# A change to a kernel

A Trainium2 kernel in raw Bass. Each change is traced through the code before it is run; then its result is given, and at the end why.

## The inputs

From the reference program:

~~~python
kernel_name = 'mk_perceiver_d2_seqx_r2_5f44da'
~~~

The reference program's inputs, by name, type and shape:

~~~text
x: float32 [1, 256, 512]
ctx_1024: float32 [1, 25088, 512]
L0_xattn_W: float32 [512, 1024]
L0_xattn_b: float32 [512]
L0_attn_Wqkv: float32 [1536, 512]
L0_attn_bqkv: float32 [1536]
L0_attn_Wo: float32 [512, 512]
L0_attn_bo: float32 [512]
L0_ffn_gate_w: float32 [16, 512]
L0_ffn_gate_bias: float32 [16]
L0_ffn_w1: float32 [16, 384, 512]
L0_ffn_w2: float32 [16, 512, 384]
L0_ffn_w3: float32 [16, 384, 512]
L0_ffn_ws1: float32 [384, 512]
L0_ffn_ws2: float32 [512, 384]
L0_ffn_ws3: float32 [384, 512]
L1_xattn_Wq: float32 [512, 512]
L1_xattn_bq: float32 [512]
L1_xattn_Wk: float32 [512, 512]
L1_xattn_bk: float32 [512]
L1_xattn_Wv: float32 [512, 512]
L1_xattn_bv: float32 [512]
L1_xattn_Wo: float32 [512, 512]
L1_xattn_bo: float32 [512]
L1_attn_w_qkv: float32 [512, 1536]
L1_attn_b_qkv: float32 [1536]
L1_attn_w_o: float32 [512, 512]
L1_attn_b_o: float32 [512]
L1_ffn_gate_w: float32 [512, 8]
L1_ffn_gate_b: float32 [8]
L1_ffn_w1: float32 [8, 512, 2048]
L1_ffn_b1: float32 [8, 2048]
L1_ffn_w2: float32 [8, 2048, 512]
L1_ffn_b2: float32 [8, 512]
L1_ffn_ln_g: float32 [512]
L1_ffn_ln_b: float32 [512]
~~~

## The kernel

This version passes the check below. Parts that the changes do not touch are left out, as marked.

~~~python
from contextlib import ExitStack
import numpy as np
import concourse.bass as bass
from concourse import mybir
P = 128
F32 = mybir.dt.float32
F32R = mybir.dt.float32r
ALU = mybir.AluOpType
ACT = mybir.ActivationFunctionType
AX = mybir.AxisListType
D = 512
NC = 4
# ... lines 13 to 21 left out
SCALE = float(1.0 / np.sqrt(np.float32(32.0)))
NEG = -1.0e30
C_L0Q, C_L0K, C_L1XQ, C_L1XK, C_L1AQ, C_L1AK = 0, 4, 8, 12, 16, 20
# ... lines 25 to 34 stand in the diff
AHEAD = 2
V_FIRST = 9
# ... lines 37 to 40 left out
PASSES = ((0, 0), (0, 1), (1, 0))
# ... lines 42 to 47 left out
wkv_hi wv_dve wv_pool wk_pool sums early_hi early_lo early_mm early_out p1_mm x_bias mean_rhs mean_mm x_mean
bq_scaled qk_mm qk_out av_mm av_out x_abias sc_mm sc_max sc_exp sc_rcp scaled turn_mm turn_dve turn_act amix_mm amix_out ao_mm x_attn
f0_xs f0_xs_act f0_hi f0_lo f0_plo f0_up f0_silu f0_mul f0_hhi f0_hlo f0_dn f0_acc gate_mm gate_sig gate_comb
ctx_hi ctx_lo kp_mm k_hi k_lo kr_out kr_hi kr_lo q_mm q_out q_split vp_mm v_out s_mm s_max s_exp s_rcp vs mix_mm ot xo_mm x_xo x_xbias
f1_xs f1_xs_act f1_hi f1_lo f1_plo f1_up f1_gelu f1_hhi f1_hlo f1_dn f1_acc g1_mm g1_sub g1_exp g1_comb g1_turn g1_pt b2_mm b2_out f1_half x_lnb y_out
""".split()
# ... lines 54 to 64 stand in the diff
    def __init__(self, sem):
        self.sem, self.n = sem, 0
    def up(self, by=1):
        self.n += by
        return by
class Waits:
    def __init__(self, e, sems):
        self.e, self.sems, self.passed = e, sems, {}
    def wait_ge(self, name, value):
        name, before = COUNTED_ON.get(name, (name, 0))
        value += before
        if self.passed.get(name, 0) < value:
            self.passed[name] = value
            self.e.wait_ge(self.sems[name], value)
# ... lines 79 to 118 left out
def lo0(x, m):
    return ("f0_plo", m + 1) if x == 0 and m < 2 else ("f0_lo", 3 * x + m - 1)
# ... lines 121 to 135 stand in the diff
        def sb(name, shape, dt=F32, over=None):
            return (over or ctx).enter_context(nc.sbuf_tensor(name, shape, dt))
        X = sb("X", [P, 2, D])
        XT = sb("XT", [P, NC, 256])
        BI = sb("BI", [P, 4, D])
        BC = sb("BC", [P, 24])
        ident = sb("ident", [P, P])
# ... lines 143 to 150 left out
        small = sb("small", [P, 1024])
        PB = ctx.enter_context(nc.psum_tensor("PB", [P, 8, 512], F32))
        vscr = nc.dram_tensor("v_scr", (2 * NST, P, D), F32, kind="Internal").ap()
        def bank(b, o=0, n=512):
            return PB[:, b, o:o + n]
# ... lines 156 to 194 left out
        RW = sb("RW", [P, 3, 4096], over=ctx)
        WSA = sb("WSA", [P, 2, 2, 2048], F32R)
        AL = sb("AL", [P, 12288], over=life)
        life.close()
        WSB = sb("WSB", [P, 2, 2, 2048], F32R)
# ... lines 200 to 203 left out
        MS = sb("MS", [P, 1024])
# ... lines 205 to 207 left out
        XG = sb("XG", [P, 2, 2, NC, 256], F32R)
        PM = sb("PM", [P, 2, 2, 256], F32R)
# ... lines 210 to 221 stand in the diff
        VR = RAW[:, :, :].rearrange("p r f -> p (r f)").rearrange("p (r n) -> p r n", r=6)
        VKEPT = WF[:, 1].rearrange("p m f -> p (m f)").rearrange("p (r n) -> p r n", r=len(KEPT))
        def v_place(r):
            return VKEPT[:, r - KEPT.start] if r in KEPT else VR[:, ring_place(r) % 6]
        sums = small[:, 0:4 * NG]
        csum = small[:, 400:404]
        w0 = W0[:, :].rearrange("p (m c n) -> p m c n", m=2, c=NC)
        SBC = AR[:, 10240:10752].rearrange("p (c i) -> p c i", c=NC)
        class Attention:
            def __init__(self, u, W, A, PT, cq, ck, rv, ro, d_w, mask, blocks, roll):
                NB = len(blocks)
                self.u, self.cq, self.ck, self.rv, self.ro, self.d_w = u, cq, ck, rv, ro, d_w
# ... lines 234 to 269 left out
        WS1 = (WSA, WSB)
        lng, lnb = LN[:, 0], LN[:, 1]
        b2 = MS[0:8, 0:512]
        b1 = MS[:, 512:640]
# ... lines 274 to 276 left out
        comb1 = small[:, 80:96].rearrange("p (i n) -> p i n", i=2)
        lg1, rk1, t81 = (small[:, o:o + 16] for o in (112, 128, 144))
        US = XT[:, :, :].rearrange("p (r b) i -> p r (b i)", r=2)
        HFX = HF1[:, :, :].rearrange("p (r b) i -> p r (b i)", r=2)
        HSX = HS1[:, :, :, :].rearrange("p (r b) h i -> p r (b h i)", r=2).rearrange("p r (h f) -> p r h f", h=2)
# ... lines 282 to 286 left out
        def sync_program(e):
# ... lines 288 to 392 left out
            def load_piece(n):
                if n >= 3:
                    w.wait_ge(*lo1(n - 3, 0))
                e.dma_start(RW[:, n % 3, 0:2048], a["l1f"][n][:, 0:2048]).then_inc(S[f"d_p{n % 3}"], 16)
                if n >= 3:
# ... lines 398 to 423 stand in the diff
            e.dma_start(WL, a["l1a"]).then_inc(S["d_wl"], 16)
            load_piece(0)
            w.wait_ge("av_mm", 4)
            load_piece(1)
            e.dma_start(LN[:, :, :], a["lngb"].unsqueeze(0).to_broadcast([P, 2, D])).then_inc(S["d_ln"], 16)
            e.dma_start(b2, a["b2"]).then_inc(S["d_b2"], 16)
            e.dma_start(MS[:, 512:680], a["l1g"]).then_inc(S["d_b1"], 16)
# ... lines 431 to 451 stand in the diff
            w.wait_ge("d_out", 32)
        def tensor_program(e):
            w = Waits(e, S)
            def idle_products(n, b):
                for _ in range(n):
                    e.matmul(bank(b, 0, 128), ident[:, :], ident[:, :], start=True, stop=True)
            def turn_x(u, b=0, idle=(0, 0), ib=5):
                w.wait_ge("const", 1)
                for i in range(2):
                    idle_products(idle[i], ib)
                    w.wait_ge("ln_xn", 2 * u + i + 1)
                    for c in range(NC):
                        m = e.transpose(bank(b + c // 2, 256 * (c % 2) + 128 * i, 128),
                                        xns[u][:, i, 128 * c:128 * c + 128], ident[:, :])
# ... lines 466 to 471 left out
            def early_v(r, parts):
# ... lines 473 to 476 left out
                for z in parts:
                    xh, wh = PASSES[z]
# ... lines 479 to 658 left out
            def project_k(u, kb=4, steps=range(3 * NC)):
                q, ch = u // 4, u % 4
                w.wait_ge("ctx_lo", 2 * q + 2)
                for n in steps:
                    z, c = n // NC, n % NC
                    wh, xh = PASSES[z]
# ... lines 665 to 668 left out
            def project_v(n, part, cs=range(NC)):
# ... lines 670 to 679 left out
                xh, wh = PASSES[part]
# ... lines 681 to 780 left out
            def up1(n):
# ... lines 782 to 787 left out
                for z, (wh, xh) in enumerate(UP_PASSES):
                    if wh:
                        w.wait_ge(*lo1(pc, 0))
                    if xh:
                        w.wait_ge("f1_xs", 3)
                    w1 = WS1[pc % 2][:, 0, wh, :].rearrange("p (c n) -> p c n", c=NC)
                    for c in range(NC):
                        m = e.matmul(bank(n % 4, 0, 256), w1[:, c, 128 * f:128 * f + 128], XS1[:, xh, c, :],
                                     start=(z == 0 and c == 0), stop=(z == 2 and c == 3))
                m.then_inc(S["f1_up"], 1)
            def down1(n, i):
# ... lines 799 to 801 left out
                w.wait_ge(*lo1(pc, 1))
                for z, (hh, wh) in enumerate(PASSES):
                    w2 = WS1[pc % 2][:, 1, wh, :].rearrange("p (f n) -> p f n", f=4)
                    m = e.matmul(bank(4 + 2 * (x % 2) + i), HS1[:, n % 4, hh, 128 * i:128 * i + 128], w2[:, f, :],
                                 start=(fc == 0 and z == 0), stop=(fc == 15 and z == 2))
# ... lines 807 to 817 stand in the diff
                e.matmul(bank(7, 16, 8), ones, rk1[:, 0:8], start=True, stop=False)
                e.matmul(bank(7, 16, 8), ones, rk1[:, 8:16], start=False, stop=True).then_inc(S["r_mm"], 1)
            def gather(p, h, cc, b):
# ... lines 821 to 846 stand in the diff
                    m = e.matmul(bank(b, 256, 1), PM[:, p % 2, i, z].bitcast(F32), CWT[:, i, s:s + 1],
# ... lines 848 to 891 stand in the diff
            def scatter(s):
                w.wait_ge("pt_out", s + 1)
                if s == 0:
                    w.wait_ge("f1_acc", 2)
                for i in range(2):
                    for h in range(2):
                        w.wait_ge(("y_hi", "y_lo")[h], s + 1)
                        t = e.matmul(bank(4 + i), PTS[:, s % 2, 128 * i:128 * i + 128], YS[:, h, :],
                                     start=(s == 0 and h == 0), stop=(s == SLOTS - 1 and h == 1))
                    if i:
                        t.then_inc(S["y_sc"], 1)
                    elif s == SLOTS - 1:
                        t.then_inc(S["f1_half"], 1)
            for n in range(16):
# ... lines 906 to 913 left out
                    m.then_inc(S["g1_mm"], 1)
# ... lines 915 to 922 stand in the diff
                if n == 4:
                    w.wait_ge("g1_comb", 1)
# ... lines 925 to 932 stand in the diff
            for m in range(NQ + 3):
                if m < NQ:
# ... lines 935 to 949 stand in the diff
                elif m - 2 < NQ:
                    down(m - 2)
        def scalar_program(e):
            w = Waits(e, S)
            def move_xt(u):
                w.wait_ge("turned", 2 * u + 2)
                e.activation(XT[:, 2:4, :], bank(1).rearrange("p (c i) -> p c i", c=2), ACT.Copy).then_inc(S["xt_act"], 1)
            w.wait_ge("d_wkv", 16)
            for c in range(NC):
                z = slice(512 * c, 512 * c + 512)
                e.activation(WKV[:, 2, c, :], wraw[:, z], ACT.Copy).then_inc(S["wkv_hi"], 1)
# ... lines 961 to 1063 left out
            def k_hi(u):
                w.wait_ge("kp_mm", u + 1)
                e.activation(KHL[:, u // 2, 0, u % 2, :], bank(KBANK[u]), ACT.Identity,
                             bias=BC[:, C_L1XK + u:C_L1XK + u + 1]).then_inc(S["k_hi"], 1)
            def exps(k, half):
# ... lines 1069 to 1072 left out
                for s in (2 * half, 2 * half + 1):
                    m = e.activation(EE[:, b, s, :], bank(2 * (k % 2) + half, 256 * (s % 2), 256), ACT.Exp,
                                     bias=nm[:, b, s:s + 1], accum_out=su[:, b, s:s + 1])
# ... lines 1076 to 1086 left out
            def split1(n, h):
                src = RW[:, n % 3, 2048 * h:2048 * h + 2048]
                w.wait_ge(f"d_w{n % 3}" if h else f"d_p{n % 3}", 16 * (n // 3 + 1))
                if n >= 2:
                    w.wait_ge("f1_dn" if h else "f1_up", 4 * (n - 2) + 4)
                for p in range(2):
                    z = slice(1024 * p, 1024 * p + 1024)
                    e.activation(WS1[n % 2][:, h, 0, z], src[:, z], ACT.Copy).then_inc(S["f1_hi"], 1)
            def gelu(n):
                w.wait_ge("f1_up", n + 1)
                if n >= 4:
                    w.wait_ge("f1_hlo", n - 3)
                e.activation(HF1[:, n % 4, :], bank(n % 4, 0, 256), ACT.Gelu,
                             bias=b1[:, n:n + 1]).then_inc(S["f1_gelu"], 1)
# ... lines 1101 to 1104 left out
            e.activation(d[:, :, 0:256 - o], s[:, :, o:256], ACT.Copy).then_inc(S["xt_act"], 1)
            e.activation(d[:, :, 256 - o:256], s[:, :, 0:o], ACT.Copy).then_inc(S["xt_act"], 1)
# ... lines 1107 to 1143 stand in the diff
                    w.wait_ge("g1_sub", 1)
                    e.activation(t81, t81, ACT.Exp).then_inc(S["g1_exp"], 1)
                if n // 4 + 1 < NPC and n % 4 in (1, 2):
                    split1(n // 4 + 1, n % 4 - 1)
# ... lines 1148 to 1161 stand in the diff
            def moments(src, i):
                e.bn_stats(st[:, i, :], src[:, i, :]).then_inc(seq.sem, seq.up())
# ... lines 1164 to 1166 left out
                e.tensor_scalar(rstd[:, i:i + 1], mv[:, i, 1:2], 1e-5, None, ALU.add).then_inc(S["ln_var"], 1)
            def normalised(u, i):
                w.wait_ge("ln_rstd", 2 * u + i + 1)
                e.tensor_scalar(xns[u][:, i, :], X[:, i, :], mv[:, i, 0:1], rstd[:, i:i + 1],
                                ALU.subtract, ALU.mult).then_inc(S["ln_xn"], 1)
# ... lines 1172 to 1180 left out
            def early_out(r):
# ... lines 1182 to 1185 left out
                e.tensor_tensor(v_place(r), bank(5 + r % 3), BI[:, BSLOT[R_XV], :], ALU.add).then_inc(S["early_out"], 1)
            for n in range(NPAIR):
                w.wait_ge(f"d_c{n % 4}", 16 * (n // 4 + 1))
                e.tensor_reduce(
                    sums[:, 8 * n:8 * n + 8], AR[:, 2048 * (n % 4):2048 * (n % 4) + 2048].rearrange("p (g f) -> p g f", f=GT),
                    axis=AX.X, op=ALU.add).then_inc(S["sums"], 1)
# ... lines 1192 to 1224 left out
            def attention(A):
# ... lines 1226 to 1238 left out
                def maxima(c):
# ... lines 1240 to 1244 left out
                    for i in range(2):
                        z0, nz = A.rng[i][0], len(A.rng[i])
                        e.tensor_reduce(nm_a[:, c, :, i], A.SM[:, c, :, 128 * z0:128 * (z0 + nz)],
                                        axis=AX.X, op=ALU.max, negate=True).then_inc(S["sc_max"], 1)
# ... lines 1249 to 1329 left out
                e.tensor_tensor(HF[:, 1, k, :], HF[:, 0, k, :], bank(k, 256, 256), ALU.mult).then_inc(S["f0_mul"], 1)
# ... lines 1331 to 1333 left out
                e.tensor_copy(HS[:, x % 2, k, 0, :], HF[:, 1, k, :]).then_inc(S["f0_hhi"], 1)
# ... lines 1335 to 1447 left out
            def maxima(k, half):
                w.wait_ge("s_mm", 2 * k + half + 1)
                e.tensor_reduce(
                    nm[:, k % RING, 2 * half:2 * half + 2], bank(2 * (k % 2) + half).rearrange("p (s i) -> p s i", s=2),
                    axis=AX.X, op=ALU.max, negate=True).then_inc(S["s_max"], 1)
# ... lines 1453 to 1536 left out
            def logits_less_max():
                w.wait_ge("g1_mm", 1)
                w.wait_ge("d_b1", 16)
                e.tensor_tensor(l3, b3, gbb.unsqueeze(1).to_broadcast([P, 2, 8]), ALU.add).then_inc(seq.sem, seq.up())
                e.wait_ge(seq.sem, seq.n)
                e.tensor_scalar(lg1, lg1, 1.0 / 0.9, None, ALU.mult).then_inc(seq.sem, seq.up())
                e.wait_ge(seq.sem, seq.n)
                e.tensor_reduce(mxv, l3, axis=AX.X, op=ALU.max).then_inc(seq.sem, seq.up())
                e.wait_ge(seq.sem, seq.n)
                e.tensor_tensor(t3, l3, mxv.unsqueeze(2).to_broadcast([P, 2, 8]), ALU.subtract).then_inc(S["g1_sub"], 1)
            def kept_and_combined():
# ... lines 1548 to 1551 left out
                e.tensor_tensor(t81, t81, rk1, ALU.mult).then_inc(seq.sem, seq.up())
                e.wait_ge(seq.sem, seq.n)
                e.tensor_reduce(sv, t3, axis=AX.X, op=ALU.add).then_inc(seq.sem, seq.up())
                e.wait_ge(seq.sem, seq.n)
# ... lines 1556 to 1597 stand in the diff
                    for i in range(2):
# ... lines 1599 to 1637 stand in the diff
                e.tensor_scalar(YS[:, 0, :], bank(6 + s % 2), WC[:, s:s + 1], None, ALU.mult).then_inc(S["y_hi"], 1)
                w.wait_ge("y_hi", s + 1)
                e.scalar_tensor_tensor(out=YS[:, 1, :], in0=bank(6 + s % 2), scalar=WC[:, s:s + 1], in1=YS[:, 0, :].bitcast(F32),
                                       op0=ALU.mult, op1=ALU.subtract).then_inc(S["y_lo"], 1)
            for n in range(16):
# ... lines 1643 to 1645 left out
                if n == 2:
# ... lines 1647 to 1671 stand in the diff
                    rest_up(0)
            for m in range(NQ + 3):
# ... lines 1674 to 1698 stand in the diff
                else:
                    w.wait_ge("f1_half", 1)
                w.wait_ge("f1_acc", 2)
                e.tensor_tensor(ACC[:, i, :], ACC[:, i, :], bank(4 + i), ALU.add).then_inc(S["f1_acc"], 1)
            def y(i):
                w.wait_ge("ln_rstd", 13 + i)
                e.scalar_tensor_tensor(out=ACC[:, i, :], in0=ACC[:, i, :], scalar=mv[:, i, 0:1], in1=lng,
                                       op0=ALU.subtract, op1=ALU.mult).then_inc(seq.sem, seq.up())
                e.wait_ge(seq.sem, seq.n)
                w.wait_ge("x_lnb", i + 1)
                e.scalar_tensor_tensor(out=X[:, i, :], in0=ACC[:, i, :], scalar=rstd[:, i:i + 1], in1=X[:, i, :],
                                       op0=ALU.mult, op1=ALU.add).then_inc(S["y_out"], 1)
# ... lines 1711 to 1716 left out
        def gpsimd_program(e):
# ... lines 1718 to 1755 left out
                    e.tensor_tensor(d[1], src, d[0].bitcast(F32), ALU.subtract).then_inc(S["early_lo"], 1)
# ... lines 1757 to 1863 left out
            for n in range(16):
                w.wait_ge("f1_hhi", n + 1)
                e.tensor_tensor(HS1[:, n % 4, 1, :], HF1[:, n % 4, :], HS1[:, n % 4, 0, :].bitcast(F32),
                                ALU.subtract).then_inc(S["f1_hlo"], 1)
                if n in (5, 6):
# ... lines 1869 to 1881 stand in the diff
        @block.sync
        def _(e):
# ... lines 1884 to 1896 left out
def layout(inp):
# ... lines 1898 to 1911 left out
    w1 = np.concatenate([f["L0_ffn_w1"], f["L0_ffn_ws1"][None]])
    w2 = np.concatenate([f["L0_ffn_w2"], f["L0_ffn_ws2"][None]])
    w3 = np.concatenate([f["L0_ffn_w3"], f["L0_ffn_ws3"][None]])
    l0f = np.stack([flat(rows(w1[e].T), rows(w3[e].T), rows(w2[e].T)) for e in range(17)])
    l1f = []
# ... lines 1917 to 1950 left out
~~~

## The check

Each version is built for the chip and then run in the instruction-level simulator with its race detector on. The run must end, and the outputs must be finite and agree with the reference within bounds. A version can fail by a data race, a semaphore race, a deadlock, NaN or inf, wrong values, a read of memory that it has not written, or a refusal by the build. The simulator fills memory that was never written with NaN and refuses most reads of bytes that still belong to an earlier tile. The race detector takes semaphore waits and drains, with what follows from them, as order. Queue order serves between TensorE's matmuls and transposes, except in the row-tile case below; on another engine it does not order a compute instruction's write after an earlier compute instruction's read, whatever the distance. It also counts as data races, when nothing orders them, two engines on one PSUM bank and 32-partition quadrant, reads included; two matmuls from different row tiles of one tiling mode into one bank and quadrant; and two Pool instructions in which different Q7 cores both read or both write the same 16 partitions, the cores being counted from each operand's start partition. A wait on an engine's compute instruction covers its earlier compute instructions. Most reads of SBUF or PSUM bytes last written under another tensor's name are refused, padding included.

## Change 1, to the kernel above

~~~diff
--- before.py
+++ after.py
@@ -25,10 +25,24 @@
 R_L0X, R_L0V, R_L0O, R_XV, R_XO, R_AV, R_AO = range(7)
 BSLOT = [0, 1, 2, 3, 0, 1, 2]
 NPC = 4
+EXPERTS = 7
+SLOTS_OF = ((0, 1), (2,), (3, 4), (5,), (6, 7), (8,), (9,))
 SLOTS = 10
-OWN = 7
-NQ = 4 * SLOTS
+SEQ = [(s, x, q) for x in range(EXPERTS) for q in range(4) for s in SLOTS_OF[x]]
+NQ = len(SEQ)
+PIECES = 4 * EXPERTS
 PAIRS = SLOTS // 2
+PIECE_LAST = [max(m for m in range(NQ) if SEQ[m][1:] == (n // 4, n % 4)) for n in range(PIECES)]
+SLOT_FIRST = [min(m for m in range(NQ) if SEQ[m][0] == s) for s in range(SLOTS)]
+SLOT_LAST = [max(m for m in range(NQ) if SEQ[m][0] == s) for s in range(SLOTS)]
+GATHER = {SLOT_FIRST[2 * p] - 5 + z: (p, z // 2, z % 2) for p in range(1, PAIRS) for z in range(4)}
+PLACE = {SLOT_FIRST[2 * p] - 6: p for p in range(1, PAIRS)}
+TURN_PLACE = {SLOT_LAST[s] - 1: s for s in range(SLOTS)}
+RESULT = {SLOT_LAST[s] + 3: s for s in range(SLOTS)}
+CAST_UP = {PIECE_LAST[n - 2]: n for n in range(2, PIECES)}
+CAST_UP[-1] = 1
+CAST_DOWN = {PIECE_LAST[n - 2] + 3: n for n in range(2, PIECES)}
+CAST_DOWN.update({1: 0, 2: 1})
 LATE_V = {753: [(128, 0)], 755: [(128, 1)], 757: [(128, 2)], 761: [(129, 0)], 763: [(129, 1)], 765: [(129, 2)], 767: [(130, 0)], 768: [(130, 1)], 769: [(130, 2)], 771: [(131, 0)], 773: [(131, 1)], 775: [(131, 2)]}
 TURN_BANK = (4, 5, 0, 1)
 TURN_ACT = (0, 1, 9, 11, 13, 15)
@@ -54,11 +68,11 @@
 COUNTED_ON = {
     "d_w0": ("d_c1", 192), "d_w1": ("d_c2", 192), "d_w2": ("d_c3", 192), "d_b1o": ("d_g0", 16),
     "r_const": ("wv_pool", 1), "r_mm": ("p1_mm", 2), "r_tab": ("mean_rhs", 1), "r_place": ("wv_dve", 3),
-    "xt_hi": ("wkv_hi", 8), "xt_lo": ("f0_plo", 2), "ga_mm": ("gate_mm", 1), "ga_out": ("f0_acc", 34),
+    "r_cum": ("f0_acc", 34), "xt_hi": ("wkv_hi", 8), "xt_lo": ("f0_plo", 2), "ga_mm": ("gate_mm", 1), "ga_out": ("gate_sig", 1),
     "pt_mm": ("mean_mm", 1), "pt_out": ("x_mean", 2), "s1_hi": ("f0_hi", 51), "s1_lo": ("f0_lo", 49),
-    "s2_hi": ("f0_silu", 51), "s2_lo": ("f0_mul", 51), "s2_plo": ("f0_hlo", 51), "u_mm": ("f0_up", 51),
-    "u_out": ("f0_xs", 3), "t_mm": ("early_mm", 64), "h_gelu": ("f0_xs_act", 1), "h_hi": ("f0_hhi", 51),
-    "h_lo": ("early_lo", 32), "h_dn": ("f0_dn", 34), "y_hi": ("gate_comb", 1), "y_lo": ("early_out", 64),
+    "s2_hi": ("f0_silu", 51), "s2_lo": ("f0_mul", 51), "u_mm": ("f0_up", 51),
+    "u_out": ("early_hi", 32), "t_mm": ("early_mm", 64), "h_gelu": ("f0_xs_act", 1), "h_hi": ("f0_hhi", 51),
+    "h_lo": ("f0_xs", 3), "h_dn": ("f0_dn", 34), "y_hi": ("gate_comb", 1), "y_lo": ("early_out", 64),
     "y_sc": ("q_mm", 4),
 }
 class Tally:
@@ -121,15 +135,13 @@
 def lo1(n, h):
     return ("f1_plo", 2 * h + 2) if n == 0 else ("f1_lo", 4 * (n - 1) + 2 * h + 2)
 def before_up(m):
-    return ("f1_gelu", 13 + m) if m < 2 else ("u_out", m - 1)
+    return ("u_out", m) if m else ("f1_gelu", 13)
 def before_turn(m):
-    return ("f1_gelu", 15 + m) if m < 2 else ("h_gelu", m - 1)
+    return ("h_gelu", m) if m else ("f1_gelu", 14)
 def before_gelu(m):
     return ("f1_hlo", 14 + 2 * m) if m < 2 else ("h_lo", m - 1)
 def down_done(m):
     return ("f1_dn", 16 + 2 * m + 2) if m < 0 else ("h_dn", m + 1)
-def gathered(s):
-    return 4 + 2 * min(s, 2 * PAIRS - 2)
 def build(nc, a):
     ctx = ExitStack()
     with ctx:
@@ -210,12 +222,13 @@
         PTS = sb("PTS", [P, 2, 256], F32R)
         YS = sb("YS", [P, 2, D], F32R)
         KON = sb("KON", [P, 256])
+        CUM = sb("CUM", [P, 24])
         IO1 = sb("IO1", [P, P])
         RQ = sb("RQ", [P, 2, SLOTS])
         CWT = sb("CWT", [P, 2, SLOTS])
         WC = sb("WC", [P, SLOTS])
-        B1O = sb("B1O", [P, SLOTS - OWN, 16])
-        EI = sb("EI", [P, SLOTS - OWN], mybir.dt.int32)
+        B1O = sb("B1O", [P, EXPERTS, 16])
+        EI = sb("EI", [P, EXPERTS], mybir.dt.int32)
         S = {name: ctx.enter_context(nc.semaphore(name)) for name in SEMAPHORES}
         S.update((name, S[held]) for name, (held, _) in COUNTED_ON.items())
         wraw = WF[:, 0].rearrange("p m f -> p (m f)")[:, 0:2048]
@@ -398,26 +411,23 @@
                     w.wait_ge(*lo1(n - 3, 1))
                 e.dma_start(RW[:, n % 3, 2048:4096], a["l1f"][n][:, 2048:4096]).then_inc(S[f"d_w{n % 3}"], 16)
             expert = []
-            def slot_weights(m, h):
-                z = slice(2048 * h, 2048 * h + 2048)
-                if m // 4 < OWN:
-                    return a["l1f"][4 + m][:, z]
-                return a["l1f"][bass.ds(expert[m // 4 - OWN] * 4 + m % 4, 1), :, z].rearrange("o p f -> (o p) f")
-            def load_up(m):
-                n = 4 + m
-                if m < 3:
-                    w.wait_ge(*lo1(n - 3, 0))
+            def slot_weights(n, h):
+                return a["l1f"][bass.ds(expert[n // 4] * 4 + n % 4, 1), :, 2048 * h:2048 * h + 2048].rearrange("o p f -> (o p) f")
+            def load_up(n):
+                if n % 4 == 0:
+                    expert.append(e.value_load(EI[0:1, n // 4:n // 4 + 1], min_val=0, max_val=7))
+                    e.dma_start(B1O[:, n // 4, :], a["l1g"][:, bass.ds(expert[n // 4] * 16, 16)]).then_inc(S["d_b1o"], 16)
+                if n < 3:
+                    w.wait_ge(*lo1(n + 1, 0))
                 else:
-                    w.wait_ge("s1_lo", 2 * (m - 3) + 2)
-                e.dma_start(RW[:, n % 3, 0:2048], slot_weights(m, 0)).then_inc(S[f"d_p{n % 3}"], 16)
-            def load_down(m):
-                n = 4 + m
-                if m < 3:
-                    w.wait_ge(*lo1(n - 3, 1))
+                    w.wait_ge("s1_lo", 2 * (n - 3) + 2)
+                e.dma_start(RW[:, (4 + n) % 3, 0:2048], slot_weights(n, 0)).then_inc(S[f"d_p{(4 + n) % 3}"], 16)
+            def load_down(n):
+                if n < 3:
+                    w.wait_ge(*lo1(n + 1, 1))
                 else:
-                    w.wait_ge("s2_lo", m - 2)
-                    w.wait_ge("s2_plo", m - 2)
-                e.dma_start(RW[:, n % 3, 2048:4096], slot_weights(m, 1)).then_inc(S[f"d_w{n % 3}"], 16)
+                    w.wait_ge("s2_lo", 2 * (n - 3) + 2)
+                e.dma_start(RW[:, (4 + n) % 3, 2048:4096], slot_weights(n, 1)).then_inc(S[f"d_w{(4 + n) % 3}"], 16)
             w.wait_ge("d_s1", 256 * NPAIR)
             e.dma_start(WO[:, :, :], a["l1x"][:, 2048:4096].rearrange("p (c n) -> p c n", c=NC)).then_inc(S["d_wo"], 16)
             w.wait_ge("vp_mm", v_count(NT - 1))
@@ -431,21 +441,16 @@
             w.wait_ge("ao_mm", 4)
             load_piece(2)
             load_piece(3)
+            w.wait_ge("r_tab", 1)
             load_up(0)
             load_up(1)
             load_down(0)
+            load_down(1)
             load_up(2)
-            load_down(1)
-            load_up(3)
-            for m in range(NQ - 2):
-                if m + 4 == 4 * OWN:
-                    w.wait_ge("r_tab", 1)
-                    for o in range(SLOTS - OWN):
-                        expert.append(e.value_load(EI[0:1, o:o + 1], min_val=0, max_val=7))
-                        e.dma_start(B1O[:, o, :], a["l1g"][:, bass.ds(expert[o] * 16, 16)]).then_inc(S["d_b1o"], 16)
-                if m + 4 < NQ:
-                    load_up(m + 4)
-                load_down(m + 2)
+            for n in range(3, PIECES):
+                load_up(n)
+                load_down(n - 1)
+            load_down(PIECES - 1)
             for i in range(2):
                 w.wait_ge("y_out", i + 1)
                 e.dma_start(a["out"][:, i, :], X[:, i, :]).then_inc(S["d_out"], 16)
@@ -807,11 +812,10 @@
                 if i:
                     m.then_inc(S["f1_dn"], 1)
             def route():
-                w.wait_ge("b2_out", 2)
                 w.wait_ge("g1_comb", 1)
                 w.wait_ge("r_const", 1)
                 upto, ones = KON[:, 0:128], KON[:, 128:256]
-                e.matmul(bank(6, 0, 128), ones, upto, start=True, stop=True)
+                e.matmul(bank(6, 256, 128), ones, upto, start=True, stop=True)
                 e.matmul(bank(7, 0, 8), upto, rk1[:, 0:8], start=True, stop=True)
                 e.matmul(bank(7, 8, 8), upto, rk1[:, 8:16], start=True, stop=False)
                 e.matmul(bank(7, 8, 8), ones, rk1[:, 0:8], start=False, stop=True)
@@ -821,26 +825,24 @@
                 w.wait_ge("r_place", p + 1)
                 w.wait_ge(("xt_hi", "xt_lo")[h], 2)
                 if p == 0:
-                    w.wait_ge("r_tab", 1)
+                    w.wait_ge("b2_out", 2)
                     if h:
                         w.wait_ge("ga_out", cc + 1)
                 else:
-                    s = 2 * (p - 1) + h
-                    w.wait_ge("ga_out", gathered(s) + cc)
-                    if s:
-                        w.wait_ge("y_lo", s)
+                    w.wait_ge("f1_gelu", 15)
+                    w.wait_ge("ga_out", 4 * p + 2 * h + cc)
                 for c in (2 * cc, 2 * cc + 1):
                     for i in range(2):
                         m = e.matmul(bank(b, 256 * (c % 2), 256), XTK[:, h, i, 128 * c:128 * c + 128], PM[:, p % 2, i, :],
                                      start=(i == 0), stop=(i == 1))
                 m.then_inc(S["ga_mm"], 1)
             def turn_place(s):
-                p, b = s // 2, 6 + (s + 1) % 2
+                p, b = s // 2, 3
                 z = slice(128 * (s % 2), 128 * (s % 2) + 128)
                 w.wait_ge("r_place", p + 1)
-                w.wait_ge("ga_out", gathered(s + 1))
+                w.wait_ge("f1_gelu", 16)
                 if s:
-                    w.wait_ge("y_lo", s)
+                    w.wait_ge("pt_out", s)
                 for i in range(2):
                     e.transpose(bank(b, 128 * i, 128), PM[:, p % 2, i, z].bitcast(F32), ident[:, :])
                 for i in range(2):
@@ -848,44 +850,43 @@
                                  start=(i == 0), stop=(i == 1))
                 m.then_inc(S["pt_mm"], 1)
             def up(m):
-                s, q = m // 4, m % 4
-                p = s // 2
+                s, x, q = SEQ[m]
+                p, n = s // 2, 4 * x + q
                 w.wait_ge(*before_up(m))
-                w.wait_ge("s1_hi", 2 * m + 2)
+                w.wait_ge("s1_hi", 2 * n + 2)
                 w.wait_ge("ga_out", 4 * p + 2)
-                w1 = [WS1[m % 2][:, 0, h, :].rearrange("p (c n) -> p c n", c=NC) for h in range(2)]
+                w1 = [WS1[n % 2][:, 0, h, :].rearrange("p (c n) -> p c n", c=NC) for h in range(2)]
                 for z, (xh, wh) in enumerate(((0, 0), (1, 0), (0, 1))):
                     if xh:
                         w.wait_ge("ga_out", 4 * p + 4)
                     if wh:
-                        w.wait_ge("s1_lo", 2 * m + 2)
+                        w.wait_ge("s1_lo", 2 * n + 2)
                     for c in range(NC):
-                        t = e.matmul(bank(m % 2), XG[:, p % 2, xh, c, 128 * (s % 2):128 * (s % 2) + 128], w1[wh][:, c, :],
+                        t = e.matmul(bank(0), XG[:, p % 2, xh, c, 128 * (s % 2):128 * (s % 2) + 128], w1[wh][:, c, :],
                                      start=(z == 0 and c == 0), stop=(z == 2 and c == 3))
                 t.then_inc(S["u_mm"], 1)
             def turn(m):
                 w.wait_ge(*before_turn(m))
                 w.wait_ge("u_out", m + 1)
                 for k in range(4):
-                    t = e.transpose(bank(2 + m % 2, 128 * k, 128), US[:, m % 2, 128 * k:128 * k + 128], ident[:, :])
+                    t = e.transpose(bank(1, 128 * k, 128), US[:, m % 2, 128 * k:128 * k + 128], ident[:, :])
                 t.then_inc(S["t_mm"], 1)
             def down(m):
-                s, q = m // 4, m % 4
+                s, x, q = SEQ[m]
+                n = 4 * x + q
                 w.wait_ge("h_hi", m + 1)
-                w.wait_ge("s2_hi", 2 * m + 2)
+                w.wait_ge("s2_hi", 2 * n + 2)
                 if q == 0:
-                    w.wait_ge("ga_out", gathered(s))
-                    if s:
-                        w.wait_ge("pt_out", s)
+                    w.wait_ge("ga_out", 4)
                     if s >= 2:
                         w.wait_ge("y_lo", s - 1)
-                w2 = [WS1[m % 2][:, 1, h, :].rearrange("p (f n) -> p f n", f=4) for h in range(2)]
+                w2 = [WS1[n % 2][:, 1, h, :].rearrange("p (f n) -> p f n", f=4) for h in range(2)]
                 for z, (hh, wh) in enumerate(PASSES):
                     if hh:
                         w.wait_ge("h_lo", m + 1)
                     for k in range(4):
                         if wh:
-                            w.wait_ge("s2_lo" if k < 2 else "s2_plo", m + 1)
+                            w.wait_ge("s2_lo", 2 * n + k // 2 + 1)
                         t = e.matmul(bank(6 + s % 2), HSX[:, m % 2, hh, 128 * k:128 * k + 128], w2[wh][:, k, :],
                                      start=(q == 0 and z == 0 and k == 0), stop=(q == 3 and z == 2 and k == 3))
                 t.then_inc(S["h_dn"], 1)
@@ -915,8 +916,6 @@
                 if n >= 2:
                     for i in range(2):
                         down1(n - 2, i)
-                if n == 8:
-                    route()
                 if n in (12, 13):
                     for cc in range(2):
                         gather(0, n - 12, cc, 6 + cc)
@@ -925,8 +924,10 @@
                     for i in range(2):
                         m = e.transpose(PB[0:8, 6, 128 * i:128 * i + 128], comb1[:, i, :], ident[:, :])
                     m.then_inc(S["g1_turn"], 1)
+                    route()
                 if n == 6:
                     w.wait_ge("g1_pt", 1)
+                    w.wait_ge("r_cum", 1)
                     w.wait_ge("d_b2", 16)
                     for i in range(2):
                         e.matmul(bank(6 + i), pT[:, i, :], b2, start=True, stop=True).then_inc(S["b2_mm"], 1)
@@ -935,15 +936,12 @@
                     up(m)
                 if 0 <= m - 1 < NQ:
                     turn(m - 1)
-                if m >= 6 and (m - 6) % 4 == 0:
-                    scatter((m - 6) // 4)
-                s = (m - 2) // 4
-                if m >= 2 and s < SLOTS:
-                    b = 6 + (s + 1) % 2
-                    if (m - 2) % 4 < 2 and s // 2 + 1 < PAIRS:
-                        gather(s // 2 + 1, s % 2, (m - 2) % 4, b)
-                    if (m - 2) % 4 == 2:
-                        turn_place(s)
+                if m in RESULT:
+                    scatter(RESULT[m])
+                if m in GATHER:
+                    gather(*GATHER[m], 2)
+                if m in TURN_PLACE:
+                    turn_place(TURN_PLACE[m])
                 if m < 2:
                     for i in range(2):
                         down1(14 + m, i)
@@ -1107,37 +1105,46 @@
             attention(attn[1])
             take_xt(5, XS1, "f1_xs")
             w.wait_ge("d_b1", 16)
-            def cast_up(m):
-                n = 4 + m
-                w.wait_ge(f"d_p{n % 3}", 16 * (n // 3 + 1))
-                if m < 2:
-                    w.wait_ge("f1_up", 12 + 4 * m)
+            def cast_up(n):
+                w.wait_ge(f"d_p{(4 + n) % 3}", 16 * ((4 + n) // 3 + 1))
+                if n < 2:
+                    w.wait_ge("f1_up", 12 + 4 * n)
                 else:
-                    w.wait_ge("u_mm", m - 1)
+                    w.wait_ge("u_mm", PIECE_LAST[n - 2] + 1)
                 for p in range(2):
                     z = slice(1024 * p, 1024 * p + 1024)
-                    e.activation(WS1[m % 2][:, 0, 0, z], RW[:, n % 3, z], ACT.Copy).then_inc(S["s1_hi"], 1)
-            def cast_down(m):
-                n = 4 + m
-                w.wait_ge(f"d_w{n % 3}", 16 * (n // 3 + 1))
-                if m < 2:
-                    w.wait_ge("f1_dn", 12 + 4 * m)
+                    e.activation(WS1[n % 2][:, 0, 0, z], RW[:, (4 + n) % 3, z], ACT.Copy).then_inc(S["s1_hi"], 1)
+            def cast_down(n):
+                w.wait_ge(f"d_w{(4 + n) % 3}", 16 * ((4 + n) // 3 + 1))
+                if n < 2:
+                    w.wait_ge("f1_dn", 12 + 4 * n)
                 else:
-                    w.wait_ge("h_dn", m - 1)
+                    w.wait_ge("h_dn", PIECE_LAST[n - 2] + 1)
                 for p in range(2):
                     z = slice(1024 * p, 1024 * p + 1024)
-                    e.activation(WS1[m % 2][:, 1, 0, z], RW[:, n % 3, 2048:4096][:, z], ACT.Copy).then_inc(S["s2_hi"], 1)
+                    e.activation(WS1[n % 2][:, 1, 0, z], RW[:, (4 + n) % 3, 2048:4096][:, z], ACT.Copy).then_inc(S["s2_hi"], 1)
+            def up_out(m):
+                w.wait_ge("u_mm", m + 1)
+                if m >= 2:
+                    w.wait_ge("t_mm", m - 1)
+                else:
+                    w.wait_ge("g1_sub", 1)
+                e.activation(US[:, m % 2, :], bank(0), ACT.Copy).then_inc(S["u_out"], 1)
             def slot_gelu(m):
-                s, q = m // 4, m % 4
+                s, x, q = SEQ[m]
                 w.wait_ge("t_mm", m + 1)
                 w.wait_ge(*before_gelu(m))
-                if s >= OWN:
-                    w.wait_ge("d_b1o", 16 * (SLOTS - OWN))
+                w.wait_ge("d_b1o", 16 * (x + 1))
                 for k in range(4):
                     f = 4 * q + k
-                    bias = b1[:, 16 * (s + 1) + f:16 * (s + 1) + f + 1] if s < OWN else B1O[:, s - OWN, f:f + 1]
-                    t = e.activation(HFX[:, m % 2, 128 * k:128 * k + 128], bank(2 + m % 2, 128 * k, 128), ACT.Gelu, bias=bias)
+                    t = e.activation(HFX[:, m % 2, 128 * k:128 * k + 128], bank(1, 128 * k, 128), ACT.Gelu, bias=B1O[:, x, f:f + 1])
                 t.then_inc(S["h_gelu"], 1)
+            def gather_out(p, h, cc, b):
+                w.wait_ge("ga_mm", 4 * p + 2 * h + cc + 1)
+                if p >= 2:
+                    w.wait_ge("u_mm", SLOT_LAST[2 * p - 3] + 1)
+                e.activation(XG[:, p % 2, h, 2 * cc:2 * cc + 2, :], bank(b).rearrange("p (c j) -> p c j", c=2),
+                             ACT.Copy).then_inc(S["ga_out"], 1)
             for n in range(16):
                 gelu(n)
                 if n == 2:
@@ -1148,14 +1155,22 @@
                 if n in (3, 4):
                     w.wait_ge("ln_xn", 12)
                     e.activation(XTK[:, 0, n - 3, :], XNM[:, n - 3, :], ACT.Copy).then_inc(S["xt_hi"], 1)
+                if n in (12, 13):
+                    for cc in range(2):
+                        gather_out(0, n - 12, cc, 6 + cc)
                 if n == 13:
                     cast_up(0)
             for m in range(-1, NQ + 1):
+                if m in CAST_DOWN:
+                    cast_down(CAST_DOWN[m])
+                if 0 <= m < NQ:
+                    up_out(m)
                 if 0 <= m - 1 < NQ:
-                    cast_down(m - 1)
                     slot_gelu(m - 1)
-                if m + 2 < NQ:
-                    cast_up(m + 2)
+                if m in GATHER:
+                    gather_out(*GATHER[m], 2)
+                if m in CAST_UP:
+                    cast_up(CAST_UP[m])
         def vector_program(e):
             w = Waits(e, S)
             seq = Tally(S["dve_seq"])
@@ -1556,42 +1571,52 @@
                 e.reciprocal(sv, sv).then_inc(seq.sem, seq.up())
                 e.wait_ge(seq.sem, seq.n)
                 e.tensor_tensor(comb1, t3, sv.unsqueeze(2).to_broadcast([P, 2, 8]), ALU.mult).then_inc(S["g1_comb"], 1)
-            NO = SLOTS - OWN
-            ov, before, key, num, no_f = (small[:, o:o + 7] for o in (176, 184, 192, 200, 208))
-            oh = small[:, 216:216 + 7 * NO].rearrange("p (o e) -> p o e", o=NO)
-            pick = small[:, 240:240 + 14 * NO].rearrange("p (i o e) -> p i o e", i=2, o=NO)
-            t77 = small[:, 288:337].rearrange("p (a b) -> p a b", a=7)
+            ov, before, rest, least, num = (small[:, o:o + 7] for o in (176, 184, 192, 200, 208))
+            t77, oh = (small[:, o:o + 49].rearrange("p (a b) -> p a b", a=7) for o in (216, 272))
+            pick = small[:, 328:328 + 98].rearrange("p (i o e) -> p i o e", i=2, o=7)
+            rk_x, wt_x = (small[:, o:o + 14].rearrange("p (i n) -> p i n", i=2) for o in (428, 444))
+            rk_o, wt_o = (small[:, o:o + 14].rearrange("p (i n) -> p i n", i=2) for o in (460, 476))
+            no_f = small[:, 492:499]
             lt3 = lt[:, :].rearrange("p (a b) -> p a b", a=16)
             rk3 = rk1.rearrange("p (i n) -> p i n", i=2)
-            oh4 = oh.unsqueeze(1).to_broadcast([P, 2, NO, 7])
+            oh4 = oh.unsqueeze(1).to_broadcast([P, 2, 7, 7])
             def done(m):
                 m.then_inc(seq.sem, seq.up())
                 e.wait_ge(seq.sem, seq.n)
             def ranks_in_experts():
                 w.wait_ge("r_mm", 1)
-                e.tensor_copy(IO1[:, :], bank(6, 0, 128)).then_inc(seq.sem, seq.up())
-                e.tensor_tensor(RQ[:, :, 0:OWN], bank(7, 0, 16).rearrange("p (i n) -> p i n", i=2)[:, :, 1:8], rk3[:, :, 1:8],
+                e.tensor_copy(IO1[:, :], bank(6, 256, 128)).then_inc(seq.sem, seq.up())
+                e.tensor_copy(CUM[:, :], bank(7, 0, 24)).then_inc(S["r_cum"], 1)
+                w.wait_ge("r_cum", 1)
+                e.tensor_tensor(rk_x, CUM[:, 0:16].rearrange("p (i n) -> p i n", i=2)[:, :, 1:8], rk3[:, :, 1:8],
                                 ALU.mult).then_inc(seq.sem, seq.up())
-                e.tensor_copy(CWT[:, :, 0:OWN], comb1[:, :, 1:8]).then_inc(seq.sem, seq.up())
-                done(e.tensor_scalar(ov, bank(7, 17, 7), 128.0, None, ALU.is_gt))
+                e.tensor_reduce(num, lt3[:, 0:7, :], axis=AX.X, op=ALU.add).then_inc(seq.sem, seq.up())
+                done(e.tensor_scalar(ov, CUM[:, 17:24], 128.0, None, ALU.is_gt))
                 done(e.tensor_tensor(t77, lt3[:, 0:7, 0:7], ov.unsqueeze(1).to_broadcast([P, 7, 7]), ALU.mult))
                 done(e.tensor_reduce(before, t77, axis=AX.X, op=ALU.add))
-                done(e.scalar_tensor_tensor(out=key, in0=before, scalar=1.0, in1=ov, op0=ALU.add, op1=ALU.mult))
-                for o in range(NO):
-                    e.tensor_scalar(oh[:, o, :], key, float(o + 1), None, ALU.is_equal).then_inc(seq.sem, seq.up())
-                done(e.tensor_reduce(num, lt3[:, 1:8, :], axis=AX.X, op=ALU.add))
-            def overflow_tables():
-                done(e.tensor_tensor(pick, oh4, RQ[:, :, 0:OWN].unsqueeze(2).to_broadcast([P, 2, NO, 7]), ALU.mult))
-                done(e.tensor_reduce(RQ[:, :, OWN:SLOTS], pick, axis=AX.X, op=ALU.add))
-                e.tensor_scalar(RQ[:, :, OWN:SLOTS], RQ[:, :, OWN:SLOTS], -128.0, None, ALU.add).then_inc(seq.sem, seq.up())
-                done(e.tensor_tensor(pick, oh4, CWT[:, :, 0:OWN].unsqueeze(2).to_broadcast([P, 2, NO, 7]), ALU.mult))
-                done(e.tensor_reduce(CWT[:, :, OWN:SLOTS], pick, axis=AX.X, op=ALU.add))
-                done(e.tensor_tensor(pick[:, 0], oh, num.unsqueeze(1).to_broadcast([P, NO, 7]), ALU.mult))
-                done(e.tensor_reduce(no_f[:, 0:NO], pick[:, 0], axis=AX.X, op=ALU.add))
-                e.tensor_copy(EI[:, :], no_f[:, 0:NO]).then_inc(S["r_tab"], 1)
+                done(e.tensor_tensor(rest, num, before, ALU.subtract))
+                e.tensor_scalar(least, rest, 2.0, 1.0, ALU.mult, ALU.add).then_inc(seq.sem, seq.up())
+                done(e.tensor_scalar(rest, rest, -2.0, 12.0, ALU.mult, ALU.add))
+                done(e.tensor_tensor(least, least, rest, ALU.min))
+                done(e.scalar_tensor_tensor(out=rest, in0=before, scalar=2.0, in1=least, op0=ALU.mult, op1=ALU.subtract))
+                done(e.tensor_tensor(rest, rest, ov, ALU.mult))
+                done(e.tensor_tensor(rest, rest, least, ALU.add))
+                done(e.tensor_tensor(oh, num.unsqueeze(2).to_broadcast([P, 7, 7]), rest.unsqueeze(1).to_broadcast([P, 7, 7]),
+                                     ALU.is_equal))
+                done(e.tensor_tensor(t77, oh, num.unsqueeze(1).to_broadcast([P, 7, 7]), ALU.mult))
+                done(e.tensor_reduce(no_f, t77, axis=AX.X, op=ALU.add))
+                e.tensor_scalar(EI[:, :], no_f, 1.0, None, ALU.add).then_inc(S["r_tab"], 1)
+            def slot_tables():
+                done(e.tensor_tensor(pick, oh4, rk_x.unsqueeze(2).to_broadcast([P, 2, 7, 7]), ALU.mult))
+                done(e.tensor_reduce(rk_o, pick, axis=AX.X, op=ALU.add))
+                done(e.tensor_tensor(pick, oh4, comb1[:, :, 1:8].unsqueeze(2).to_broadcast([P, 2, 7, 7]), ALU.mult))
+                done(e.tensor_reduce(wt_o, pick, axis=AX.X, op=ALU.add))
+                for x in range(EXPERTS):
+                    for z, s in enumerate(SLOTS_OF[x]):
+                        e.tensor_scalar(RQ[:, :, s:s + 1], rk_o[:, :, x:x + 1], -128.0 * z, None, ALU.add).then_inc(seq.sem, seq.up())
+                        e.tensor_copy(CWT[:, :, s:s + 1], wt_o[:, :, x:x + 1]).then_inc(seq.sem, seq.up())
+                e.wait_ge(seq.sem, seq.n)
             def place(p):
-                if p == 0:
-                    w.wait_ge("r_tab", 1)
                 if p >= 2:
                     w.wait_ge("pt_mm", 2 * (p - 2) + 2)
                 for z in range(2):
@@ -1599,39 +1624,34 @@
                         s = 2 * p + z
                         m = e.tensor_scalar(PM[:, p % 2, i, 128 * z:128 * z + 128], IO1[:, :], RQ[:, i, s:s + 1], None, ALU.is_equal)
                 m.then_inc(S["r_place"], 1)
-            def gather_out(p, h, cc, b):
-                w.wait_ge("ga_mm", 4 * p + 2 * h + cc + 1)
-                if p >= 2:
-                    w.wait_ge("u_mm", 8 * (p - 2) + 8)
-                e.tensor_copy(XG[:, p % 2, h, 2 * cc:2 * cc + 2, :], bank(b).rearrange("p (c j) -> p c j", c=2)).then_inc(S["ga_out"], 1)
             def place_out(s):
-                b = 6 + (s + 1) % 2
+                b = 3
                 w.wait_ge("pt_mm", s + 1)
                 if s >= 2:
                     w.wait_ge("y_sc", s - 1)
                 e.tensor_copy(PTS[:, s % 2, :], bank(b, 0, 256))
                 e.tensor_copy(WC[:, s:s + 1], bank(b, 256, 1)).then_inc(S["pt_out"], 1)
-            def rest_up(m):
+            def rest_up(n):
                 for p in range(2):
                     z = slice(1024 * p, 1024 * p + 1024)
-                    w.wait_ge("s1_hi", 2 * m + p + 1)
-                    e.tensor_tensor(WS1[m % 2][:, 0, 1, z], RW[:, (4 + m) % 3, z], WS1[m % 2][:, 0, 0, z].bitcast(F32),
+                    w.wait_ge("s1_hi", 2 * n + p + 1)
+                    e.tensor_tensor(WS1[n % 2][:, 0, 1, z], RW[:, (4 + n) % 3, z], WS1[n % 2][:, 0, 0, z].bitcast(F32),
                                     ALU.subtract).then_inc(S["s1_lo"], 1)
-            def rest_down(m):
-                w.wait_ge("s2_hi", 2 * m + 1)
-                e.tensor_tensor(WS1[m % 2][:, 1, 1, 0:1024], RW[:, (4 + m) % 3, 2048:3072], WS1[m % 2][:, 1, 0, 0:1024].bitcast(F32),
-                                ALU.subtract).then_inc(S["s2_lo"], 1)
-            def up_out(m):
-                w.wait_ge("u_mm", m + 1)
-                if m >= 2:
-                    w.wait_ge("t_mm", m - 1)
-                e.tensor_copy(US[:, m % 2, :], bank(m % 2)).then_inc(S["u_out"], 1)
+            def rest_down(n):
+                for p in range(2):
+                    z = slice(1024 * p, 1024 * p + 1024)
+                    w.wait_ge("s2_hi", 2 * n + p + 1)
+                    e.tensor_tensor(WS1[n % 2][:, 1, 1, z], RW[:, (4 + n) % 3, 2048:4096][:, z], WS1[n % 2][:, 1, 0, z].bitcast(F32),
+                                    ALU.subtract).then_inc(S["s2_lo"], 1)
             def slot_hidden(m):
                 w.wait_ge("h_gelu", m + 1)
                 w.wait_ge(*down_done(m - 2))
                 e.tensor_copy(HSX[:, m % 2, 0, :], HFX[:, m % 2, :]).then_inc(S["h_hi"], 1)
+                w.wait_ge("h_hi", m + 1)
+                e.tensor_tensor(HSX[:, m % 2, 1, :], HFX[:, m % 2, :], HSX[:, m % 2, 0, :].bitcast(F32),
+                                ALU.subtract).then_inc(S["h_lo"], 1)
             def result(s):
-                w.wait_ge("h_dn", 4 * s + 4)
+                w.wait_ge("h_dn", SLOT_LAST[s] + 1)
                 w.wait_ge("pt_out", s + 1)
                 if s:
                     w.wait_ge("y_sc", s)
@@ -1647,25 +1667,21 @@
                     ranks(rk1, lg1, 8, 2)
                 if n == 3:
                     kept_and_combined()
-                if n == 5:
+                if n == 4:
                     w.wait_ge("g1_turn", 1)
                     e.tensor_copy(pT, PB[0:8, 6, 0:256].rearrange("p (i n) -> p i n", i=2)).then_inc(S["g1_pt"], 1)
-                if n == 6:
+                    ranks_in_experts()
+                if n == 7:
                     for i in range(2):
                         w.wait_ge("b2_mm", i + 1)
                         e.tensor_copy(ACC[:, i, :], bank(6 + i)).then_inc(S["b2_out"], 1)
                 if n == 8:
-                    ranks_in_experts()
-                if n == 10:
-                    overflow_tables()
+                    slot_tables()
                 if n == 11:
                     place(0)
                     w.wait_ge("d_ln", 16)
                     for i in range(2):
                         e.tensor_tensor(X[:, i, :], X[:, i, :], lnb, ALU.add).then_inc(S["x_lnb"], 1)
-                if n in (12, 13):
-                    for cc in range(2):
-                        gather_out(0, n - 12, cc, 6 + cc)
                 if n // 4 + 1 < NPC and n % 4 in (1, 2):
                     split1(n // 4 + 1, n % 4 - 1)
                 if n == 14:
@@ -1674,25 +1690,18 @@
                 if m == 2:
                     for i in range(2):
                         add1(0, i)
-                if m >= 6 and (m - 6) % 4 == 0:
-                    result((m - 6) // 4)
-                if m + 1 < NQ:
-                    rest_up(m + 1)
-                if 0 <= m - 1 < NQ:
-                    rest_down(m - 1)
-                if m < NQ:
-                    up_out(m)
-                if m % 8 == 1 and m // 8 + 1 < PAIRS:
-                    place(m // 8 + 1)
-                s = (m - 2) // 4
-                if m >= 2 and s < SLOTS:
-                    b = 6 + (s + 1) % 2
-                    if (m - 2) % 4 < 2 and s // 2 + 1 < PAIRS:
-                        gather_out(s // 2 + 1, s % 2, (m - 2) % 4, b)
-                    if (m - 2) % 4 == 2:
-                        place_out(s)
+                if m in RESULT:
+                    result(RESULT[m])
+                if m - 1 in CAST_UP:
+                    rest_up(CAST_UP[m - 1])
+                if m in CAST_DOWN:
+                    rest_down(CAST_DOWN[m])
+                if m in PLACE:
+                    place(PLACE[m])
                 if 0 <= m - 1 < NQ:
                     slot_hidden(m - 1)
+                if m in TURN_PLACE:
+                    place_out(TURN_PLACE[m])
             def add_slots(i):
                 if i:
                     w.wait_ge("y_sc", SLOTS)
@@ -1869,13 +1878,6 @@
                     w.wait_ge("xt_hi", n - 4)
                     e.tensor_tensor(XTK[:, 1, n - 5, :], XNM[:, n - 5, :], XTK[:, 0, n - 5, :].bitcast(F32),
                                     ALU.subtract).then_inc(S["xt_lo"], 1)
-            for m in range(NQ):
-                w.wait_ge("s2_hi", 2 * m + 2)
-                e.tensor_tensor(WS1[m % 2][:, 1, 1, 1024:2048], RW[:, (4 + m) % 3, 3072:4096],
-                                WS1[m % 2][:, 1, 0, 1024:2048].bitcast(F32), ALU.subtract).then_inc(S["s2_plo"], 1)
-                w.wait_ge("h_hi", m + 1)
-                e.tensor_tensor(HSX[:, m % 2, 1, :], HFX[:, m % 2, :], HSX[:, m % 2, 0, :].bitcast(F32),
-                                ALU.subtract).then_inc(S["h_lo"], 1)
             for i in range(2):
                 rstd_of(6, i)
         block = ctx.enter_context(nc.Block())
~~~

### Trace

1. The diff, hunk by hunk.
   - Tables: `EXPERTS`, `SLOTS_OF`, `SEQ`, `PIECES` = 28, and the `GATHER`, `PLACE`, `TURN_PLACE`, `RESULT`, `CAST_UP`, `CAST_DOWN` schedules.
   - `COUNTED_ON`: `r_cum` is new; `ga_out`, `u_out` and `h_lo` move; `s2_plo` goes.
   - `before_up` and `before_turn` change; `gathered` goes.
   - SBUF: `CUM` is new, `B1O` and `EI` grow to 7 entries.
   - Loads: every routed piece comes through `EI`.
   - Tensor: `route()` moves from n == 8 to n == 4 and writes bank 6 columns 256:384; later gathers use bank 2, `turn_place` bank 3, `up` bank 0, `turn` bank 1.
   - Scalar: takes `up_out` and `gather_out`.
   - Vector: new position arithmetic in `small`, `slot_tables`, `rest_down` for both halves, `h_lo`.
   - Pool: its routed-slot loop is removed.

2. Schedule numbers. `SEQ` gives slots 0 and 1 m = 0..7, slot 2 m = 8..11, slots 3 and 4 m = 12..19, slot 5 m = 20..23, slots 6 and 7 m = 24..31, slot 8 m = 32..35, slot 9 m = 36..39. So NQ = 40. `GATHER` keys are 3..6, 8..11, 19..22, 27..30; `PLACE` keys are 2, 7, 18, 26. `TURN_PLACE` keys are 5, 6, 10, 17, 18, 22, 29, 30, 34, 38. No table loses a key to a collision.

3. Can `place` overwrite `PM` in use? place(2) at m = 7 waits `pt_mm` 2, and slots 0 and 1 are turned at m = 5 and 6. place(3) at 18 waits 4, with slot 3 turned at 17. place(4) at 26 waits 6, with slot 5 turned at 22. Each wait is reachable and covers the readers.

4. Do the weights deadlock? cast_up(2) runs at m = 1 and waits `u_mm` 2, up(1) being issued at m = 1. cast_down(2) runs at m = 4 and waits `h_dn` 2; down(1) is issued at m = 3. load_up(5) waits `s1_lo` 6, which rest_up(2) gives at vector m = 2. load_down(27) waits `s2_lo` 50, from rest_down(24). The printed order has no cycle here. The initial `r_tab` wait stands after load_piece(3), so the early pieces that lead to n == 4 are already requested.

5. Is the position arithmetic a permutation? For non-overflow rank r, min(2r+1, 12-2r) is 1, 3, 5, 6, 4, 2, 0. Overflow experts take 0, 2, 4. Three overflows leave ranks 0..3 at 1, 3, 5, 6. The two-slot positions in `SLOTS_OF` are 0, 2, 4, so they match, and `EI` gets the number plus one. The intended values are sound.

6. Are the hazards inside that arithmetic closed? `done(e.tensor_tensor(rest, num, before, ...))` is waited on. Then `e.tensor_scalar(least, rest, 2.0, 1.0, ...)` reads `rest`, with only `.then_inc(seq.sem, seq.up())`. The very next instruction is `done(e.tensor_scalar(rest, rest, -2.0, 12.0, ...))`, which writes `rest`, columns 192:199 of `small`. `done` waits after its own instruction, so nothing stands between the read and the write. Under the stated check, queue order on this engine does not order a write after an earlier read. That is an unordered write-after-read on every schedule.

7. The neighbouring vector lines. `before`, `t77`, `oh` and the second `pick` write each follow a `done`. `CUM` is written and waited on through `r_cum` before `rk_x` reads it, and `r_cum` 1 also covers the earlier `IO1` copy. In `slot_tables` the `RQ` and `CWT` columns are disjoint, and the closing wait precedes `place(0)`. These close; the pair in step 6 does not.

8. Bank 6 at n == 4. The tensor program transposes into `PB[0:8, 6, 128 * i:128 * i + 128]`, increments `g1_turn`, and immediately calls `route()`. That waits `g1_comb` 1, already passed, and `r_const` 1, then issues `e.matmul(bank(6, 256, 128), ones, upto, ...)` over all partitions of bank 6. The vector program waits `g1_turn` 1 and then runs `e.tensor_copy(pT, PB[0:8, 6, 0:256]...)`. Could a wait keep the two apart? `g1_pt`, which says the copy is finished, is first awaited by the tensor program at n == 6, after the matmul. `r_const` cannot depend on that copy through any printed line, and it counts on `wv_pool`.

9. Different columns do not help. The Trainium skill's PSUM page says that TensorE writing and VectorE reading in the same bank and 32-partition quadrant collide even at disjoint columns. Both accesses include quadrant 0 of bank 6. The deleted `w.wait_ge("b2_out", 2)` in `route` formerly followed the `pT` copy by way of `g1_pt` and `b2_mm`; its move to `gather` leaves the early matmul unordered.

10. Later bank 6 and 7 uses. The bias products at n == 6 wait `g1_pt` and `r_cum`, which cover the `pT`, `IO1` and `CUM` reads. gather(0) waits `b2_out` 2. The first `down` into bank 6 waits `ga_out` 4. Slot 2's `down`, issued at tensor m = 10, waits `y_lo` 1, given by `result` at vector m = 9. These hand-offs close.

11. Space and operands. `CUM` adds 96 bytes, `B1O` 256 and `EI` 16 per partition, before padding; the total cannot be formed from the printed lines. Scalar copies from PSUM to SBUF and the int32 output in SBUF are ordinary engine operands. `pick` in columns 328:426 crosses `csum` at 400:404 under the same tensor name; the readers of `csum` are left out, so nothing rests on it.

12. Weighing. Steps 6 and 8 both fall in the n == 4 stage, before any routed slot runs, and neither depends on input data. No earlier deadlock or refusal shows in the printed lines. The forecast is a data race: either bank 6 between the count matmul and the `pT` copy, or the overwrite of `rest` behind its unwaited reader.

Verdict before the run: it fails with a data race (chance of passing: 4 in 100).

### Result

The version failed with a data race.

~~~text
PsumBankConflict: PSUM bank conflict (core 0): DVE READ(PB) and the earlier PE WRITE(PB) both use PSUM bank 6, partitions 0-31, and nothing orders them: the earlier instruction is PE instruction #13042 and engine DVE is only synchronized with PE instructions through #13041.
Prior Instruction I-19340 :  PE Matmult wait:S[wv_pool]>=2 out=[dt.float32@PB_set+3328:[[4096, 128], [1, 128]]] in=[dt.float32@KON_set:[[256, 128], [1, 128]], dt.float32@KON_set+128:[[256, 128], [1, 128]]] start_tensor_calc=True stop_tensor_calc=True tile_size=(128, 128) tile_position=(0, 0) 
Current Instruction I-35078 : DVE TensorCopy wait:S[g1_turn]>=1 out=[dt.float32@MS_set+768:[[1024, 8], [1, 256]]] in=[dt.float32@PB_set+3072:[[4096, 8], [1, 256]]]  update:S[g1_pt]++1
~~~

## Trying a fix

Step 8 found it: PE I-19340 is route's count matmul into bank 6, offset 3328, and DVE I-35078 is the pT copy at 3072, ordered only through PE #13041. That matmul needs g1_pt. Step 6's rest overwrite also lacks a wait, and the B1O loads have none of their own on their shared count.

~~~diff
--- before.py
+++ after.py
@@ -416,4 +416,5 @@
             def load_up(n):
                 if n % 4 == 0:
+                    w.wait_ge("d_b1o", 16 * (n // 4))
                     expert.append(e.value_load(EI[0:1, n // 4:n // 4 + 1], min_val=0, max_val=7))
                     e.dma_start(B1O[:, n // 4, :], a["l1g"][:, bass.ds(expert[n // 4] * 16, 16)]).then_inc(S["d_b1o"], 16)
@@ -815,4 +816,5 @@
                 w.wait_ge("g1_comb", 1)
                 w.wait_ge("r_const", 1)
+                w.wait_ge("g1_pt", 1)
                 upto, ones = KON[:, 0:128], KON[:, 128:256]
                 e.matmul(bank(6, 256, 128), ones, upto, start=True, stop=True)
@@ -1596,5 +1598,5 @@
                 done(e.tensor_reduce(before, t77, axis=AX.X, op=ALU.add))
                 done(e.tensor_tensor(rest, num, before, ALU.subtract))
-                e.tensor_scalar(least, rest, 2.0, 1.0, ALU.mult, ALU.add).then_inc(seq.sem, seq.up())
+                done(e.tensor_scalar(least, rest, 2.0, 1.0, ALU.mult, ALU.add))
                 done(e.tensor_scalar(rest, rest, -2.0, 12.0, ALU.mult, ALU.add))
                 done(e.tensor_tensor(least, least, rest, ALU.min))
~~~

Waiting on g1_pt puts all count matmuls after the copy, which needs only g1_turn; up1(4) likely precedes it, so no cycle forms. done closes the rest overwrite. B1O[1] could be requested before slot_gelu(0) waits for B1O[0]; each load now waits for its predecessor. No space is added. The main risk is a later race hidden by the early stop. Chance of passing: 80 in 100.

The patched version passed the check.

The run confirms that the patched version passes the check; it was not run on a chip. The `g1_pt` wait cures the bank fault, but also holds `route()`'s bank 7 matmuls behind the copy, an overlap given up. The count matmul could instead use free columns of bank 7, with the `IO1` copy following. The `rest` and `d_b1o` hunks were not tested alone, so the runs prove neither necessary. That `up1(4)` comes first rests on left-out lines.

## Why change 1 failed

The deciding rule is one PSUM bank and 32-partition quadrant, whatever the columns; it stands in the check and in the Trainium skill's PSUM page. Before the change, `route()` ran at n == 8 behind `b2_out` 2, which followed the copy. That page reports a hardware error and wrong read data when such accesses overlap, so the fault can also give wrong values on a chip; this version was not run on one.

The trace in hindsight. Steps 8 and 9 decided it, with the exact pair and the moved `b2_out` wait. Step 6 follows from the check's rule on a write after an earlier read, but no message names the `rest` pair, and the first run ended at the `pT` copy, ahead of that arithmetic. The same holds for step 7's last sentence; no message names step 12's second candidate. The patched version waits between the two instructions, so its pass does not judge the pair as first written; the chip behaviour of that pair is not run either. Step 4 followed the loads without asking whether the `d_b1o` counts could be filled by a later load. Before the second `B1O` load, `load_up(3)` waits for `rest_up(0)`, which needs nothing from `slot_gelu(0)` but follows the wait in `cast_up(0)` for weights that `load_up(0)` requests after the first `B1O` load on the same queue. By the code that is likely no semaphore race; no message names one. The pass settles, for the check only, the doubts on deadlock, on space and on `pick` crossing `csum`, whose readers were left out.

To carry over. When a matmul moves earlier into a PSUM bank and 32-partition quadrant that another engine still has to evacuate, check that the reader waits for that matmul or that the matmul waits for the reader; disjoint columns do not separate them.
